# A change to a kernel

A Trainium2 kernel in Tile for eight cores. Each change is traced through the code before it is run; then its result is given, and at the end why.

## The inputs

From the reference program:

~~~python
kernel_name = 'mk_adj_preln_d2_adj_r2_426c06'
_drawn_inputs = setup_float32
def setup_float32(seed: int=0):
    np.random.seed(seed)
    _w = jnp.asarray
    def _rec_inputs():
        import jax
        import jax.numpy as jnp
        _gk = jax.random.key(0)
        x = -0.000929 + 1 * jax.random.normal(jax.random.fold_in(_gk, 1), (8192, 64), jnp.float32)
        _a = jax.random.bernoulli(jax.random.fold_in(_gk, 2), 0.000244141, (8192, 8192))
        _a = jnp.logical_or(_a, jnp.eye(8192, dtype=bool))
        _af = _a.astype(jnp.float32)
        _af = _af * jax.random.uniform(jax.random.fold_in(_gk, 3), (8192, 8192), jnp.float32, 0.05, 1)
        adj = _af
        return (x, adj)
    x, adj = _rec_inputs()
    def _L0_gnn_setup():
        import jax, jax.numpy as jnp
        import numpy as np
        HOP = 2
        N = 8192
        HIDDEN = 64
        key = jax.random.key(0)
        k1, k2, k3 = jax.random.split(key, 3)
        user_embs = jax.random.normal(k1, (N, HIDDEN), dtype=jnp.float32)
        adj = jax.random.uniform(k2, (N, N), dtype=jnp.float32)
        limit = float(np.sqrt(6.0 / (2 * HIDDEN + HIDDEN)))
        W = jax.random.uniform(k3, (HOP, 2 * HIDDEN, HIDDEN), dtype=jnp.float32, minval=-limit, maxval=limit)
        return {'user_embs': user_embs, 'adj': adj, 'W': W}
    _L0_gnn_all = _L0_gnn_setup()
    _L0_gnn_in = {k: v for k, v in _L0_gnn_all.items() if k in ('W',)}
    del _L0_gnn_all
    def _L1_gnn_setup():
        import jax, jax.numpy as jnp
        import numpy as np
        N = 8192
        NFEAT = 64
        NHID = 64
        key = jax.random.key(0)
        k1, k2, k3, k4 = jax.random.split(key, 4)
        x = jax.random.normal(k1, (N, NFEAT), dtype=jnp.float32)
        adj_matrix = jax.random.uniform(k2, (N, N), dtype=jnp.float32)
        degree_norm = jax.random.uniform(k3, (N, 1), dtype=jnp.float32)
        W = jax.random.normal(k4, (NFEAT, NHID), dtype=jnp.float32) / np.sqrt(NFEAT)
        b = jnp.zeros((NHID,), dtype=jnp.float32)
        return {'x': x, 'adj_matrix': adj_matrix, 'degree_norm': degree_norm, 'W': W, 'b': b}
    _L1_gnn_all = _L1_gnn_setup()
    _L1_gnn_in = {k: v for k, v in _L1_gnn_all.items() if k in ('W', 'b')}
    del _L1_gnn_all
    return {'x': x, 'adj': adj, 'L0_gnn_W': _L0_gnn_in['W'], 'L1_gnn_W': _L1_gnn_in['W'], 'L1_gnn_b': _L1_gnn_in['b']}
def setup_float32(seed=0):
    import zlib
    import numpy as np
    out = dict(_drawn_inputs(seed))
    spreads = {'L1_gnn_b': (0.0, 0.1)}
    factors = {}
    for name, (base, spread) in spreads.items():
        noise = np.random.default_rng([zlib.crc32(name.encode()), seed]).standard_normal(out[name].shape)
        drawn = base * np.exp(spread * noise) if base else spread * noise
        out[name] = jnp.asarray(drawn.astype(out[name].dtype))
    for name, factor in factors.items():
        out[name] = (out[name] * factor).astype(out[name].dtype)
    return out
def setup_inputs():
    return {k: jnp.asarray(v).astype(jnp.bfloat16) for k, v in setup_float32(0).items()}
~~~

## The kernel

This version passes the check below.

~~~python
import concourse.bass as bass
import concourse.tile as tile
from concourse import mybir
from concourse.masks import make_identity
BF = mybir.dt.bfloat16
FP = mybir.dt.float32
ALU = mybir.AluOpType
ACT = mybir.ActivationFunctionType
ENG = mybir.EngineType
GROUPS = [list(range(8))]
EPS = 1e-5
ZSCALE = 3.4e38
ZVAL = 1.1283791671
ROUND = 12582912.0
def input_shard_spec():
    return {}
def kernel(tc, ins, outs):
    nc = tc.nc
    x, adj, W0, W1, bias = (ins[k] for k in ("x", "adj", "L0_gnn_W", "L1_gnn_W", "L1_gnn_b"))
    out = outs[0]
    pid_sp = nc.sync.partition_id()
    adj_v = adj[:, :].rearrange("(q i s) (b f) -> s b i q f", i=32, s=64, b=4)
    x_v = x[:, :].rearrange("(p s) f -> p s f", s=64)
    out_v = out[:, :].rearrange("(p r s) f -> p r s f", r=8, s=8)
    with (
        tc.sbuf_pool(name="const", bufs=1) as const,
        tc.sbuf_pool(name="big", bufs=1) as big,
        tc.sbuf_pool(name="work", bufs=2) as work,
        tc.psum_pool(name="hop", bufs=4) as hop,
        tc.psum_pool(name="misc", bufs=2) as misc,
    ):
        Y1 = const.tile([128, 8, 512], BF, name="Y1")
        Y2A = const.tile([128, 8, 256], BF, name="Y2A")
        Y2 = {i: const.tile([128, 8, 64], BF, name="Y2_%d" % i) for i in range(6, 8)}
        Y2B = const.tile([128, 8, 128], BF, name="Y2B")
        stages = [const.tile([128, 2048], BF, name="st_%d" % i) for i in range(6)]
        nst = [0]
        pieces = ((0, 1), (1, 2), (2, 4), (4, 6), (6, 8))
        H3 = [Y1[:].rearrange("p r f -> p (r f)")[:, 512 * a:512 * b].rearrange("p (r f) -> p r f", r=8)
              for a, b in pieces]
        G = [stages[4 + i][:].rearrange("p (r f) -> p r f", r=8) for i in range(2)]
        dests = [Y1[:], Y2A[:], Y2B[:]] + [y[:] for y in Y2.values()] + H3 + G
        xo = const.tile([128, 8, 64], BF, name="xo")
        nc.sync.dma_start(out=xo[:], in_=x_v[:, bass.ds(pid_sp * 8, 8), :])
        wl = const.tile([128, 5, 64], BF, name="wl")
        for hh in range(2):
            sl = slice(64 * hh, 64 * hh + 64)
            nc.gpsimd.dma_start(out=wl[sl, 0:4, :], in_=W0[:, :, :].rearrange("k (u f) m -> f (k u) m", f=64))
            nc.gpsimd.dma_start(out=wl[sl, 4, :], in_=W1[:, :])
        brow = const.tile([1, 2, 64], BF, name="brow")
        for hh in range(2):
            nc.gpsimd.dma_start(out=brow[:, hh, :], in_=bias[None, :])
        ident = const.tile([128, 128], BF, name="ident")
        mhalf = const.tile([128, 8], FP, name="mhalf")
        nc.gpsimd.memset(mhalf[:], -0.5)
        warm = const.tile([128, 2], FP, name="warm")
        nc.scalar.activation(warm[:, 0:1], mhalf[:, 0:1], ACT.Derivative_Erf)
        make_identity(nc, ident[:])
        ones = const.tile([128, 128], BF, name="ones")
        nc.gpsimd.memset(ones[:], 1.0)
        identf = const.tile([128, 128], FP, name="identf")
        make_identity(nc, identf[:])
        selq = const.tile([128, 32], FP, name="selq")
        for b in range(4):
            nc.gpsimd.tensor_copy(selq[32 * b:32 * b + 32, :], identf[32 * b:32 * b + 32, 32 * b:32 * b + 32])
        BD = const.tile([128, 5, 128], BF, name="BD")
        nc.gpsimd.memset(BD[:], 0.0)
        for hh in range(2):
            sl = slice(64 * hh, 64 * hh + 64)
            nc.scalar.copy(BD[sl, 0:5, sl], wl[sl, :, :])
        W0T, WL = BD[:, 0, :], BD[:, 4, :]
        AT = big.tile([128, 8, 32, 256], BF, name="AT")
        AT32 = AT[:].bitcast(FP)
        with (
            tc.collective(replica_groups=GROUPS, shared_outs=dests, sems=15) as cc,
            tc.manual_schedule(engines={ENG.PE, ENG.DVE, ENG.Activation, ENG.Pool}),
        ):
            S_Y1, S_Y2, S_H3, S_G = cc.sems[0], cc.sems[1:5], cc.sems[5:10], cc.sems[10:15]
            def exchange(dst, src, sem):
                inc = cc.remote_dma_broadcast_einops(dst, src, remote_sem=sem, repeat="R p f -> S p R f")
                cc.wait_inc(sem, inc, acquire=[dst])
            def load(s, q):
                st = stages[nst[0] % 6]
                nst[0] += 1
                nc.sync.dma_start(
                    out=st[:], in_=adj_v[bass.ds(pid_sp * 8 + s, 1), :, :, q, :].rearrange("o b i f -> (o b) i f"))
                return st
            dact = const.tile([128, 4, 8], FP, name="dact")
            nc.gpsimd.memset(dact[:], 0.0)
            def transpose(st, s, q):
                nc.vector.transpose(
                    out=AT32[:, (s % 2) * 4 + s // 2, :, 32 * q:32 * q + 32],
                    in_=st[:].bitcast(FP).rearrange("p (j J) -> p J j", J=32),
                )
            dzero = const.tile([128, 4, 8], FP, name="dzero")
            nc.gpsimd.memset(dzero[:], 2048.0 * ZVAL)
            def count_zeros(st, s, q):
                sg = work.tile([128, 2048], BF, tag="sg", name="sg", bufs=3)
                nc.scalar.activation(sg[:], st[:], ACT.Derivative_Erf, scale=ZSCALE, accum_out=dzero[:, q, s:s + 1])
            def count_act(st, s, q):
                sg = work.tile([128, 2048], BF, tag="sg", name="sg", bufs=3)
                nc.scalar.activation(sg[:], st[:], ACT.Sign)
                yield
                nc.scalar.activation(sg[:], sg[:], ACT.Square, accum_out=dact[:, q, s:s + 1])
            def count_dve(st, s, q):
                nc.vector.tensor_scalar(st[:], st[:], 0.0, 0.0, ALU.not_equal, ALU.add, accum_out=dact[:, q, s:s + 1])
            def hop_block(pt, Y, lo, sp, s, start, stop, col=None):
                col = s % 2 if col is None else col
                sl = slice(64 * col, 64 * col + 64)
                for R in range(8):
                    c = 8 * R + sp
                    nc.tensor.matmul(
                        pt[:, sl], AT[:, (s % 2) * 4 + s // 2, c // 2, c % 2::2], Y[:, R, lo:lo + 64],
                        start=start and R == 0, stop=stop and R == 7, skip_group_check=True)
            pre = const.tile([128, 8, 64], FP, name="pre")
            cpad = [const.tile([128, 2, 64], BF, name="cpad_%d" % i) for i in range(2)]
            def ln_stats(src, n, dt):
                st6 = work.tile([128, n, 6], FP, tag="ln6_%d" % n, name="ln6", bufs=4 if n < 8 else 1)
                mv = work.tile([128, n, 2], FP, tag="lnmv_%d" % n, name="lnmv", bufs=4 if n < 8 else 1)
                for i in range(n):
                    nc.vector.bn_stats(st6[:, i, :], src[:, i, :])
                for i in range(n):
                    nc.vector.bn_aggr(mv[:, i, :], st6[:, i, :])
                if n == 8:
                    cen = pre
                elif n == 1:
                    cen = cpad.pop(0)
                else:
                    cen = work.tile([128, n, 64], dt, tag="lnc_%d" % n, name="lnc", bufs=3)
                for i in range(n):
                    nc.vector.tensor_scalar(cen[:, i, :], src[:, i, :], mv[:, i, 0:1], 0.0, ALU.subtract, ALU.max)
                ve = work.tile([128, n], FP, tag="lnve_%d" % n, name="lnve", bufs=4 if n < 8 else 1)
                nc.vector.tensor_scalar(ve[:], mv[:, :, 1], EPS, None, ALU.add)
                rs = work.tile([128, n], FP, tag="lnrs_%d" % n, name="lnrs", bufs=4 if n < 8 else 1)
                nc.gpsimd.tensor_tensor(rs[:], ve[:], mhalf[:, 0:n], ALU.pow)
                return cen, rs
            h0 = const.tile([128, 8, 64], BF, name="h0")
            cen0, rs0 = ln_stats(xo, 8, FP)
            sts = {(0, q): load(0, q) for q in range(4)}
            transpose(sts[0, 0], 0, 0)
            transpose(sts[0, 1], 0, 1)
            for i in range(8):
                nc.vector.tensor_scalar(h0[:, i, :], cen0[:, i, :], rs0[:, i:i + 1], None, ALU.mult)
            h0T = const.tile([128, 4, 128], BF, name="h0T")
            ps = misc.tile([128, 512], BF, tag="m", name="ps_t")
            for t in range(4):
                nc.tensor.transpose(ps[:, t * 128:(t + 1) * 128], h0[:, 2 * t:2 * t + 2, :], ident[:])
            nc.scalar.copy(h0T[:].rearrange("p a b -> p (a b)"), ps[:])
            ps = misc.tile([128, 512], FP, tag="m", name="ps_y")
            for t in range(4):
                nc.tensor.matmul(ps[:, t * 128:(t + 1) * 128], h0T[:, t, :], W0T, start=True, stop=True)
            y1 = const.tile([128, 512], BF, name="y1")
            nc.scalar.copy(y1[:], ps[:])
            exchange(Y1[:], y1[:], S_Y1)
            ps = misc.tile([128, 64], FP, tag="m", name="ps_br")
            nc.tensor.matmul(ps[:], ones[0:1, :], brow[:, 0, :], start=True, stop=True)
            brep = const.tile([128, 64], FP, name="brep")
            nc.scalar.copy(brep[:], ps[:])
            x1 = const.tile([128, 4, 128], BF, name="x1")
            nc.gpsimd.memset(x1[:], 0.0)
            for c in cpad:
                nc.gpsimd.memset(c[:], 0.0)
            x1T = const.tile([128, 4, 128], BF, name="x1T")
            nc.gpsimd.memset(x1T[:], 0.0)
            y2 = const.tile([128, 8, 64], BF, name="y2")
            pt2 = [hop.tile([128, 128], FP, tag="hop", name="hop2") for _ in range(4)]
            h1a = hop.tile([128, 256], FP, tag="h1a", name="h1a", bufs=1)
            h1b = []
            def hop1(s):
                t, half = s // 2, s % 2
                sl = slice(64 * half, 64 * half + 64)
                if s < 4:
                    pt = h1a[:, 64 * s:64 * s + 64]
                elif s < 6:
                    if s == 4:
                        h1b.append(hop.tile([128, 128], FP, tag="hop1", name="h1b", bufs=1))
                    pt = h1b[0][:, 64 * (s - 4):64 * (s - 4) + 64]
                else:
                    pt = hop.tile([128, 64], FP, tag="hop1", name="hop1", bufs=1)[:]
                nc.tensor.matmul(pt, h0T[:, t, :], BD[:, 1, sl], start=s in (0, 4, 6, 7), stop=False,
                                 skip_group_check=True)
                for c in range(64):
                    R, sp = c // 8, c % 8
                    nc.tensor.matmul(
                        pt, AT[:, half * 4 + t, c // 2, c % 2::2], Y1[:, R, 64 * sp:64 * sp + 64],
                        start=False, stop=(c == 63 and s in (3, 5, 6, 7)), skip_group_check=True)
                return pt
            def post_batch(t0, n, src, Y, sem):
                xa = x1[:, t0:t0 + n, :].rearrange("p a b -> p (a b)")
                nc.scalar.activation(xa, src, ACT.Tanh)
                ps = misc.tile([128, 256], BF, tag="m", name="ps_x1")
                for t in range(n):
                    nc.tensor.transpose(ps[:, 128 * t:128 * t + 128], x1[:, t0 + t, :], ident[:])
                yield
                nc.scalar.copy(x1T[:, t0:t0 + n, :].rearrange("p a b -> p (a b)"), ps[:, 0:128 * n])
                ps = misc.tile([128, 256], FP, tag="m", name="ps_y2")
                for t in range(n):
                    nc.tensor.matmul(ps[:, 128 * t:128 * t + 128], x1T[:, t0 + t, :], BD[:, 2, :], start=t == 0,
                                     stop=t == n - 1, skip_group_check=True)
                ya = y2[:, 2 * t0:2 * t0 + 2 * n, :].rearrange("p a b -> p (a b)")
                nc.scalar.copy(ya, ps[:, 0:128 * n])
                exchange(Y[:], ya, sem)
            def post1(s, pt):
                t, half = s // 2, s % 2
                sl = slice(64 * half, 64 * half + 64)
                nc.scalar.activation(x1[:, t, sl], pt, ACT.Tanh)
                ps = misc.tile([128, 128], BF, tag="m", name="ps_x1")
                nc.tensor.transpose(ps[:], x1[:, t, :], ident[:])
                yield
                nc.scalar.copy(x1T[sl, t, :], ps[sl, :])
                ps = misc.tile([128, 64], FP, tag="m", name="ps_y2")
                nc.tensor.matmul(ps[:], x1T[:, t, :], BD[:, 2, sl], start=True, stop=True)
                nc.scalar.copy(y2[:, s, :], ps[:])
                exchange(Y2[s][:], y2[:, s, :], S_Y2[s - 4])
            def hop2(sp, s, stop=False):
                Y, lo = (Y2A, 64 * sp) if sp < 4 else (Y2B, 64 * (sp - 4)) if sp < 6 else (Y2[sp], 0)
                hop_block(pt2[s // 2], Y, lo, sp, s, sp == 0 and s % 2 == 0, stop)
            def residual2(s):
                sl = slice(64 * (s % 2), 64 * (s % 2) + 64)
                nc.tensor.matmul(pt2[s // 2][:, sl], x1T[:, s // 2, :], BD[:, 3, sl], start=False, stop=False,
                                 skip_group_check=True)
            fill = []
            def run(n=99):
                while fill and n > 0:
                    hop2(*fill.pop(0))
                    n -= 1
            late = {
                4: [(sp, s) for s in range(4) for sp in range(4)],
                5: [(sp, s) for s in (4, 5) for sp in range(4)],
                6: [(sp, 6) for sp in range(4)] + [(4, s) for s in range(7)] + [(5, s) for s in range(2)],
            }
            ZEROS = {(s, q) for s in range(4) for q in range(3)} | {(4, 0), (4, 3), (5, 0), (5, 1)}
            squares = []
            COUNTS = {(s, 3) for s in range(4)} | {(4, 1), (4, 2), (5, 2), (5, 3)}
            pend = None
            for s in range(8):
                for q in range(4):
                    if (s, q) not in sts:
                        sts[s, q] = load(s, q)
                    st = sts[s, q]
                    if s > 0 or q >= 2:
                        transpose(st, s, q)
                    if (s, q) == (6, 0):
                        squares += [count_act(st, s, q)]
                        next(squares[0])
                        for z in (1, 2, 3):
                            sts[6, z] = load(6, z)
                        squares += [count_act(sts[6, 1], 6, 1)]
                        next(squares[1])
                    if (s, q) in ZEROS:
                        count_zeros(st, s, q)
                        if (s, q) in ((4, 0), (5, 1)):
                            nc.scalar.activation(warm[:, 1:2], mhalf[:, 0:1], ACT.Tanh)
                    elif (s, q) in COUNTS and (s, q) != (4, 2):
                        count_dve(st, s, q)
                    if (s, q) == (4, 3):
                        count_dve(sts[4, 2], 4, 2)
                    if q == 0 and pend is not None:
                        run(2)
                        next(pend)
                        run(2)
                        next(pend, None)
                        pend = None
                        if squares:
                            next(squares.pop(0), None)
                    if q == 0:
                        run()
                pt = hop1(s)
                if s == 3:
                    pend = post_batch(0, 2, h1a[:], Y2A, S_Y2[0])
                elif s == 5:
                    pend = post_batch(2, 1, h1b[0][:], Y2B, S_Y2[1])
                elif s > 5:
                    pend = post1(s, pt)
                fill += late.get(s, [])
            for q in range(4):
                count_dve(sts[7, q], 7, q)
            hop2(5, 2)
            next(pend)
            hop2(5, 3)
            hop2(5, 4)
            for _ in pend:
                pass
            hop2(5, 5)
            hop2(5, 6)
            for s in range(7):
                hop2(6, s)
            for s in range(8):
                residual2(s)
            hop2(0, 7)
            xn = const.tile([128, 8, 64], FP, name="xn")
            zz = const.tile([128, 8, 64], BF, name="zz")
            base = const.tile([128, 8, 64], FP, name="base")
            x2s = y1[:].rearrange("p (a b) -> p a b", a=8)
            def x2_tanh(a, b):
                c = 64 * (a % 2)
                nc.scalar.activation(x2s[:, a:b, :].rearrange("p a b -> p (a b)"),
                                     pt2[a // 2][:, c:c + 64 * (b - a)], ACT.Tanh)
            def x2_stats(a, b):
                nc.vector.tensor_tensor(xn[:, a:b, :], x2s[:, a:b, :], xo[:, a:b, :], ALU.add)
                return ln_stats(xn[:, a:b, :], b - a, BF)
            def z_block(k, cen, rs):
                a, b = pieces[k]
                n = 64 * (b - a)
                pc = hop.tile([128, 128], BF, tag="hop1", name="ps_c", bufs=1)
                nc.tensor.transpose(pc[:], cen[:].rearrange("p a b -> p (a b)"), ident[:])
                cT = work.tile([128, 128], BF, tag="cT", name="cT")
                nc.scalar.copy(cT[:], pc[:])
                yield
                ps = misc.tile([128, 128], FP, tag="m", name="ps_z")
                nc.tensor.matmul(ps[:, 0:n], cT[:], WL[:, 0:n], start=True, stop=True)
                for z in range(b - a):
                    nc.scalar.mul(zz[:, a + z, :], ps[:, 64 * z:64 * z + 64], rs[:, z:z + 1])
                exchange(H3[k], zz[:, a:b, :].rearrange("p a b -> p (a b)"), S_H3[k])
                yield
                for z in range(b - a):
                    nc.scalar.mul(base[:, a + z, :], ps[:, 64 * z:64 * z + 64], rs[:, z:z + 1])
            pt3 = []
            def hop3(sp, s, stop=False):
                k = next(i for i, (a, b) in enumerate(pieces) if a <= sp < b)
                hop_block(pt3[s % 4], H3[k], 64 * (sp - pieces[k][0]), sp, s, sp == 0 and s < 4, stop, s // 4)
            def hop3_rest(s):
                for sp in range(3, 8):
                    hop3(sp, s, stop=(sp == 7 and s >= 4))
            hop2(7, 0)
            x2_tanh(0, 1)
            for sp in range(1, 5):
                hop2(sp, 7)
            hop2(7, 1, stop=True)
            x2_tanh(1, 2)
            hop2(5, 7)
            z0 = z_block(0, *x2_stats(0, 1))
            next(z0)
            hop2(6, 7)
            hop2(7, 2)
            next(z0)
            hop2(7, 3, stop=True)
            x2_tanh(2, 4)
            z1 = z_block(1, *x2_stats(1, 2))
            hop2(7, 4)
            next(z1)
            hop2(7, 5, stop=True)
            x2_tanh(4, 6)
            next(z0, None)
            next(z1)
            hop2(7, 6)
            hop2(7, 7, stop=True)
            x2_tanh(6, 8)
            z2 = z_block(2, *x2_stats(2, 4))
            next(z2)
            next(z1, None)
            pt3.extend(hop.tile([128, 128], FP, tag="hop", name="hop3") for _ in range(4))
            hop3(0, 0)
            next(z2)
            z3 = z_block(3, *x2_stats(4, 6))
            z4 = z_block(4, *x2_stats(6, 8))
            hop3(0, 1)
            next(z3)
            next(z2, None)
            hop3(0, 2)
            hop3(0, 3)
            next(z3)
            next(z4)
            next(z3, None)
            for s in range(4, 8):
                hop3(0, s)
            hop3(1, 0)
            next(z4)
            next(z4, None)
            for q in range(2, 4):
                count_dve(sts[6, q], 6, q)
            rnd = work.tile([128, 4, 8], FP, tag="rnd", name="rnd", bufs=1)
            nc.vector.tensor_scalar(rnd[:], dzero[:], 1.0 / ZVAL, ROUND, ALU.mult, ALU.add)
            nc.vector.tensor_scalar(rnd[:], rnd[:], -1.0, ROUND + 2048.0, ALU.mult, ALU.add)
            nc.vector.tensor_tensor(dact[:], dact[:], rnd[:], ALU.add)
            nc.vector.tensor_tensor(base[:], base[:], brep[:].unsqueeze(1).to_broadcast([128, 8, 64]), ALU.add)
            for s in range(1, 8):
                hop3(1, s)
            for s in range(7):
                hop3(2, s)
            hop3(2, 7)
            dn = misc.tile([128, 8], FP, tag="m", name="ps_dn")
            for q in range(4):
                nc.tensor.matmul(dn[32 * q:32 * q + 32, :], selq[:], dact[:, q, :],
                                 start=True, stop=True, skip_group_check=True)
            for sp in range(3, 6):
                hop3(sp, 0)
            hop3(6, 0)
            hop3(7, 0)
            dnat = const.tile([128, 8], FP, name="dnat")
            nc.vector.tensor_scalar(dnat[:], dn[:], 1.0, None, ALU.max)
            nc.gpsimd.tensor_tensor(dnat[:], dnat[:], mhalf[:], ALU.pow)
            nc.vector.tensor_scalar(dnat[:], dnat[:], -1.0, None, ALU.mult)
            og = const.tile([128, 8, 64], BF, name="og")
            for t in range(4):
                for s in (2 * t, 2 * t + 1):
                    if s > 0:
                        hop3_rest(s)
                    col = 64 * (s // 4)
                    nc.vector.scalar_tensor_tensor(
                        pre[:, s, :], pt3[s % 4][:, col:col + 64], dnat[:, s:s + 1], base[:, s, :], ALU.mult, ALU.add)
                    nc.vector.scalar_tensor_tensor(og[:, s, :], pre[:, s, :], 0.0, xn[:, s, :], ALU.max, ALU.add)
                    if t == 3:
                        lo = 64 * (s - 4)
                        exchange(G[1][:, :, lo:lo + 64], og[:, s, :], S_G[s - 3])
                if t < 3:
                    exchange(G[t // 2][:, :, 128 * (t % 2):128 * (t % 2) + 128],
                             og[:, 2 * t:2 * t + 2, :].rearrange("p a b -> p (a b)"), S_G[t])
                if t % 2 == 1:
                    nc.sync.dma_start(
                        out=out_v[:, :, 2 * t - 2:2 * t + 2, :].rearrange("p r s f -> p r (s f)"), in_=G[t // 2])
~~~

## The check

Each version is built for the chip and then run in the instruction-level simulator with its race detector on. The run must end, and the outputs must be finite and agree with the reference within bounds. A version can fail by a data race, a semaphore race, a deadlock, NaN or inf, wrong values, a read of memory that it has not written, or a refusal by the build. The simulator fills memory that was never written with NaN and refuses most reads of bytes that still belong to an earlier tile. Tile gives a tile its slot at its first write; tiles of one tag take their slots in the order in which the code first writes them, while other ready work may be reordered; a deadlock over slots is found when the kernel is built.

## Change 1, to the kernel above

~~~diff
--- before.py
+++ after.py
@@ -33,12 +33,12 @@
         Y2A = const.tile([128, 8, 256], BF, name="Y2A")
         Y2 = {i: const.tile([128, 8, 64], BF, name="Y2_%d" % i) for i in range(6, 8)}
         Y2B = const.tile([128, 8, 128], BF, name="Y2B")
-        stages = [const.tile([128, 2048], BF, name="st_%d" % i) for i in range(6)]
+        stages = [const.tile([128, 2048], BF, name="st_%d" % i) for i in range(7)]
         nst = [0]
         pieces = ((0, 1), (1, 2), (2, 4), (4, 6), (6, 8))
         H3 = [Y1[:].rearrange("p r f -> p (r f)")[:, 512 * a:512 * b].rearrange("p (r f) -> p r f", r=8)
               for a, b in pieces]
-        G = [stages[4 + i][:].rearrange("p (r f) -> p r f", r=8) for i in range(2)]
+        G = [stages[i][:].rearrange("p (r f) -> p r f", r=8) for i in range(2)]
         dests = [Y1[:], Y2A[:], Y2B[:]] + [y[:] for y in Y2.values()] + H3 + G
         xo = const.tile([128, 8, 64], BF, name="xo")
         nc.sync.dma_start(out=xo[:], in_=x_v[:, bass.ds(pid_sp * 8, 8), :])
@@ -80,7 +80,7 @@
                 inc = cc.remote_dma_broadcast_einops(dst, src, remote_sem=sem, repeat="R p f -> S p R f")
                 cc.wait_inc(sem, inc, acquire=[dst])
             def load(s, q):
-                st = stages[nst[0] % 6]
+                st = stages[nst[0] % 7]
                 nst[0] += 1
                 nc.sync.dma_start(
                     out=st[:], in_=adj_v[bass.ds(pid_sp * 8 + s, 1), :, :, q, :].rearrange("o b i f -> (o b) i f"))
~~~

### Trace

1. The hunks.
 - `stages` goes from six to seven const tiles of [128, 2048] BF, 4096 bytes per partition each.
 - `G` moves from `stages[4 + i]` to `stages[i]`, i = 0, 1. It feeds `dests` (`shared_outs`), the last exchanges on S_G, and the two output DMAs.
 - `load` takes `nst[0] % 7` in place of `% 6`. No semaphore, PSUM tag or shape changes.

2. Space grows by 4096 bytes, so the total is added up, with small tiles rounded to 32 bytes.
 - Exchange buffers: Y1 8192, Y2A 4096, two Y2 2048, Y2B 2048 = 16384. Seven stages 28672, giving 45056.
 - xo 1024, wl 640, brow 256, ident 256, mhalf 32, warm 32, ones 256, identf 512, selq 128, BD 1280: 49472.
 - dact and dzero 256, pre 2048, cpad 512, h0 1024, h0T 1024, y1 1024, brep 256: 55616.
 - x1, x1T, y2 3072, xn 2048, zz 1024, base 2048, dnat 32, og 1024: 64864.
 - AT is 8*32*256*2 = 131072: 195936.
 - work: sg 3*4096 = 12288; n = 8 statistics 320; n = 1 statistics 512; n = 2 statistics 640; lnc_2 768; cT 512; rnd 128: 15168.
 - Total 211104. The Trainium skill's SBUF page gives 224 KiB less 16 KiB of descriptor scratch, about 208 KiB or 212992 bytes. About 1888 bytes remain. Any hidden allocation inside the collective or `make_identity` is not printed. On the printed lines it fits.

3. Which load lands in which stage? The four loads of s = 0 are n = 0..3; the loop adds n = 4s + q. At (6, 0) the loads of (6, 1), (6, 2), (6, 3) come early but still as n = 25, 26, 27, and `if (s, q) not in sts` prevents a second load. So n = 4s + q throughout, 32 loads.
 - First trips: n = 0..6 use stages 0..6; n = 7, (1, 3), reuses stage 0 from (0, 0).
 - Middle: n = 18, (4, 2), is in stage 4.
 - Last: n = 24..27 in stages 3, 4, 5, 6; n = 28..31 in stages 0, 1, 2, 3.

4. Can a load overwrite data whose reader is written later in the code? Deferred readers are the suspects.
 - (4, 2) is counted at (4, 3) by `count_dve(sts[4, 2], 4, 2)`. Its stage 4 is next written by n = 25, loaded at (6, 0), later in the code.
 - (6, 0) in stage 3 is overwritten by n = 31. Its readers are the transpose and the `Sign` activation; the deferred `Square` reads `sg`, not `st`.
 - (6, 2) and (6, 3), in stages 5 and 6, are counted near the end by `for q in range(2, 4): count_dve(sts[6, q], 6, q)`. Their next loads would be n = 33 and 34, which do not exist.
 - The four (7, q) counts follow the loop; no later load exists.
 No reader loses its tile.

5. Can a load wait for ever? n = 24..27 wait for readers of n = 17..20, that is (4, 1), (4, 2), (4, 3), (5, 0). All are transposed and counted before `(s, q) == (6, 0)`. n = 31 waits for (6, 0)'s transpose and Sign, issued long before. Every wait points to earlier code, so no cycle arises.

6. Do incoming G writes hit stages that still hold needed data? `G` on stages 0 and 1 covers n = 28 and 29, (7, 0) and (7, 1). With six stages, 28 % 6 = 4 and 29 % 6 = 5: the old G covered the same two loads. The late-counted (6, 2) and (6, 3) would be fatal, but step 4 puts them in stages 5 and 6.

7. What orders a peer's write into G after this core's reads and in-place `count_dve(sts[7, q], 7, q)`? A peer's og needs hop3 over all eight sp, hence H3 pieces from every core. This core's H3[0] comes from `x2_stats(0, 1)`, whose vector work follows the four counts on VectorE, a strict FIFO queue under the manual schedule; its rs and zz then feed `exchange(H3[0], ...)`. The transposes of (7, 0) and (7, 1) are earlier still on that queue. A peer's wait on S_H3 therefore precedes its G writes, and the chain closes.

8. Are G's shapes and readers right? Each stage has 2048 columns, viewed as 8 by 256. Halves at 0 and 128 fill G[0]; 0..127, then lo = 128 and 192, fill G[1] for s = 4..7. The output DMAs read `G[t // 2]` after the acquired waits. S_G indices 0..4 are untouched. The loads' source slice is unchanged.

9. Weighing: the riskiest new access is the remote write into stages 0 and 1, closed by 28 % 7 = 0 and 29 % 7 = 1 with the H3 chain of step 7. The remaining doubt is space, with under 2 KiB left. The forecast is a pass, with a refusal for lack of space the main alternative.

Verdict before the run: it passes the check (chance of passing: 86 in 100).

### Result

The version passed the check.

## Why change 1 passed

A near version failed with a data race:

~~~text
concourse.bass_interp.WorkerRaceCondition: Worker process crashed during simulation: 1 (exit code 1), 2 (exit code 1), 3 (exit code 1), 4 (exit code 1), 6 (exit code 1), 7 (exit code 1), 8 (exit code 1)
Worker 1 raised bass_rust.RaceCondition: Multi-core race on st_5_121: prior op issued by core 0, current op issued by core 6 (detected on core 0)
WRITE(st_5_121) without proper synchronization with prior op WRITE(st_5_121) which is core 0 DVE instruction #112, but this WRITE is only synchronized with core 0 DVE instructions through #111.
[cut]
~~~

From that version to this one:

~~~diff
--- before.py
+++ after.py
@@ -39,5 +39,5 @@
         H3 = [Y1[:].rearrange("p r f -> p (r f)")[:, 512 * a:512 * b].rearrange("p (r f) -> p r f", r=8)
               for a, b in pieces]
-        G = [stages[4 + i][:].rearrange("p (r f) -> p r f", r=8) for i in range(2)]
+        G = [stages[i][:].rearrange("p (r f) -> p r f", r=8) for i in range(2)]
         dests = [Y1[:], Y2A[:], Y2B[:]] + [y[:] for y in Y2.values()] + H3 + G
         xo = const.tile([128, 8, 64], BF, name="xo")
~~~

The risky spot is the pair of stages that peers overwrite with the final result. Adjacency load n = 4s + q uses stage n % 7, so `(6, 2)` and `(6, 3)` sit in stages 5 and 6. Their in-place counts come late: `for q in range(2, 4): count_dve(sts[6, q], 6, q)`, after every H3 exchange.

`G = [stages[i][:]...` avoids them: stages 0 and 1 last hold n = 28 and 29, tiles `(7, 0)` and `(7, 1)`. Their transposes and counts precede `x2_stats(0, 1)` on VectorE. H3[0] depends on those statistics, and a peer's `og` needs every core's H3 pieces. The `cc.wait_inc` call itself stops no engine: the peer's hop3 matmuls read the H3 buffers named in `acquire=[dst]`, so those reads wait for the count, and `og` and the G sends come after them.

The near version kept `stages[4 + i]`, putting `G[1]` on stage 5, still due the `(6, 2)` count. The message names `st_5_121`, with core 6's write ordered only through core 0 DVE #111. Counting the printed vector instructions from 1 in code order, one per call, makes #111 the last `ve` addition of `x2_stats(6, 8)` and #112 the `(6, 2)` count. The message does not name those lines, but its prior op is a DVE write to stage 5, and only one exists: stage 5 holds (1, 1), (3, 0), (4, 3) and (6, 2), the transposes only read a stage, and of these four tiles only (6, 2) goes through `count_dve`, which writes in place.

The rule, from code and message: a remote write needs a dependence chain from each of the owner's earlier accesses to the bytes that it overwrites.

On a chip. No chip run of this version is shown, and a pass in the simulator leaves that open.

The trace in hindsight. The forecast was right. Steps 6 and 7 decided it together: 28 % 7 = 0 and 29 % 7 = 1 place `G` on the two tiles finished early, and the H3 chain orders their counts before peers' writes. Step 6 also foresaw that `(6, 2)` and `(6, 3)` under `G` would be fatal, which the near version's message bears out for `(6, 2)`; `(6, 3)`, in stage 6, was under `G` in neither version. The byte total recounts to 211104, leaving under 2 KiB of about 208 KiB. Step 2 left unprinted allocations open; the result settles that the build accepted the space.

To carry over. When the length of a staging ring changes and some of its slots are reused as remote destinations, recompute which tile last sits in each destination slot, and check that a dependence chain leads from each of its accesses, including in-place counts, to the send on which the peers' writes depend.
